# A change to a kernel

A Trainium2 kernel in Tile for eight cores. Each change is traced through the code before it is run; then its result is given, and at the end why.

## The inputs

From the reference program:

~~~python
kernel_name = 'mk_decoder_postln_d1_seqx_r8_ff77a2'
~~~

The reference program's inputs, by name, type and shape, before any split over the cores:

~~~text
x: bfloat16 [128, 64, 128]
ctx_1024: bfloat16 [128, 64, 128]
L0_attn_W_in: bfloat16 [384, 128]
L0_attn_W_out: bfloat16 [128, 128]
L0_attn_ln_g: bfloat16 [128]
L0_attn_ln_b: bfloat16 [128]
L0_xattn_ln1_g: bfloat16 [128]
L0_xattn_ln1_b: bfloat16 [128]
L0_xattn_ln2_g: bfloat16 [128]
L0_xattn_ln2_b: bfloat16 [128]
L0_xattn_Wq: bfloat16 [128, 1024]
L0_xattn_Wkv: bfloat16 [128, 2048]
L0_xattn_Wo: bfloat16 [1024, 128]
L0_ffn_W1: bfloat16 [8, 128, 512]
L0_ffn_b1: bfloat16 [8, 512]
L0_ffn_W2: bfloat16 [8, 512, 128]
L0_ffn_b2: bfloat16 [8, 128]
L0_ffn_Wg: bfloat16 [128, 8]
L0_ffn_bg: bfloat16 [8]
~~~

## The kernel

This version passes the check below.

~~~python
import numpy as np
import ml_dtypes
from concourse import mybir
FP = mybir.dt.float32
BF = mybir.dt.bfloat16
AF = mybir.ActivationFunctionType
ALU = mybir.AluOpType
AX = mybir.AxisListType
LAG = 6
NT = 8
EPS = 1e-5
TRUE_MAX = False
V_ON_DVE = (3,)
BLOCKS = [(0, 4), (4, 4)]
def input_shard_spec():
    ax = ("core_a", "core_b", "hbm")
    return {"x": (ax, None, None), "ctx_1024": (ax, None, None)}
def kernel(tc, ins, outs):
    with tc.nc.allow_low_precision(reason="bf16 matmul operands"):
        _body(tc, ins, outs)
def _tables():
    inv = 1.0 / 10000.0 ** (np.arange(0, 64, 2, dtype=np.float32) / 64)
    fr = np.arange(64, dtype=np.float32)[:, None] * inv[None, :]
    fr = np.repeat(fr, 2, axis=-1)
    sg = np.tile(np.array([-1.0, 1.0], np.float32), 32)
    cs = np.concatenate([np.cos(fr), np.sin(fr) * sg], axis=1)
    cs = np.concatenate([cs, cs], axis=0)
    blk = np.kron(np.eye(2), np.ones((64, 64)))
    eye = np.eye(128)
    return np.concatenate([eye, 2 * eye, blk, cs], axis=1).astype(ml_dtypes.bfloat16)
def _sel():
    s = np.zeros((16, 16, 128), np.float32)
    for j in range(16):
        s[j, j, :] = 1.0
    return s.reshape(16, 2048).astype(ml_dtypes.bfloat16)
def _body(tc, ins, outs):
    nc = tc.nc
    V, S, G, T = nc.vector, nc.scalar, nc.gpsimd, nc.tensor
    tab_d = nc.inline_tensor(_tables(), name="tab_const")
    sel_d = nc.inline_tensor(_sel(), name="sel_const")
    with (
        tc.sbuf_pool(name="const", bufs=1) as cp,
        tc.sbuf_pool(name="w2", bufs=2) as wp,
        tc.sbuf_pool(name="w3", bufs=3) as wp3,
        tc.sbuf_pool(name="w6", bufs=6) as wp6,
        tc.psum_pool(name="pb", bufs=4) as pb,
        tc.psum_pool(name="pm", bufs=4) as pm,
    ):
        xv = ins["x"].rearrange("b s d -> (b s) d").rearrange("(t p) d -> p t d", p=128)
        cv = ins["ctx_1024"].rearrange("b s d -> (b s) d").rearrange("(t p) d -> p t d", p=128)
        X = cp.tile([128, NT, 128], BF, name="X")
        C = cp.tile([128, NT, 128], BF, name="C")
        tab = cp.tile([128, 512], BF, name="tab")
        win = cp.tile([128, 3, 128], BF, name="win")
        vecA = cp.tile([2, 128], BF, name="vecA")
        vecB = cp.tile([4, 128], BF, name="vecB")
        wq = cp.tile([128, 1024], BF, name="wq")
        wkv = cp.tile([128, 2048], BF, name="wkv")
        wout = cp.tile([128, 128], BF, name="wout")
        for i, n in enumerate(["L0_attn_ln_g", "L0_attn_ln_b"]):
            nc.scalar.dma_start(out=vecA[i:i + 1, :], in_=ins[n][:].unsqueeze(0))
        nc.sync.dma_start(out=X[:, 0:2, :], in_=xv[:, 0:2, :])
        nc.sync.dma_start(out=tab[:], in_=tab_d[:, :])
        nc.sync.dma_start(out=win[:], in_=ins["L0_attn_W_in"].rearrange("(c p) d -> p c d", p=128))
        nc.sync.dma_start(out=X[:, 2:4, :], in_=xv[:, 2:4, :])
        nc.sync.dma_start(out=C[:, 0:2, :], in_=cv[:, 0:2, :])
        nc.sync.dma_start(out=wq[:], in_=ins["L0_xattn_Wq"][:, :])
        nc.sync.dma_start(out=wkv[:], in_=ins["L0_xattn_Wkv"][:, :])
        for i, n in enumerate(["L0_xattn_ln1_g", "L0_xattn_ln1_b", "L0_xattn_ln2_g", "L0_xattn_ln2_b"]):
            nc.scalar.dma_start(out=vecB[i:i + 1, :], in_=ins[n][:].unsqueeze(0))
        nc.sync.dma_start(out=wout[:], in_=ins["L0_attn_W_out"][:, :])
        nc.sync.dma_start(out=C[:, 2:4, :], in_=cv[:, 2:4, :])
        nc.sync.dma_start(out=X[:, 4:8, :], in_=xv[:, 4:8, :])
        nc.sync.dma_start(out=C[:, 4:8, :], in_=cv[:, 4:8, :])
        wo = cp.tile([128, 8, 128], BF, name="wo")
        nc.sync.dma_start(out=wo[:], in_=ins["L0_xattn_Wo"].rearrange("(p c) d -> p c d", c=8))
        if TRUE_MAX:
            sel = cp.tile([16, 16, 128], BF, name="sel")
            nc.sync.dma_start(out=sel[:].rearrange("p a b -> p (a b)"), in_=sel_d[:, :])
        wg = cp.tile([128, 8], BF, name="wg")
        nc.sync.dma_start(out=wg[:], in_=ins["L0_ffn_Wg"][:, :])
        bg = cp.tile([1, 8], BF, name="bg")
        nc.sync.dma_start(out=bg[:], in_=ins["L0_ffn_bg"][:].unsqueeze(0))
        b2 = cp.tile([8, 128], BF, name="b2")
        nc.sync.dma_start(out=b2[:], in_=ins["L0_ffn_b2"][:, :])
        b1r = cp.tile([8, 512], BF, name="b1r")
        nc.sync.dma_start(out=b1r[:], in_=ins["L0_ffn_b1"][:, :])
        w1 = cp.tile([128, 8, 512], BF, name="w1")
        nc.sync.dma_start(out=w1[:], in_=ins["L0_ffn_W1"].rearrange("e d f -> d e f"))
        w2 = cp.tile([128, 8, 4, 128], BF, name="w2")
        nc.sync.dma_start(out=w2[:], in_=ins["L0_ffn_W2"].rearrange("e (p c) d -> p e c d", c=4))
        idn, idn2, blk = tab[:, 0:128], tab[:, 128:256], tab[:, 256:384]
        cos, sin = tab[:, 384:448], tab[:, 448:512]
        nh = cp.tile([128, 16], FP, name="nh")
        V.memset(nh[:], -0.5)
        ones = cp.tile([128, 128], BF, name="ones")
        V.memset(ones[:], 1.0)
        NV = 8
        Vt = cp.tile([128, NV, 16, 66], BF, name="Vt")
        V.memset(Vt[:, :, :, 64:66], 1.0)
        X2T = cp.tile([128, NT * 128], BF, name="X2T")
        warm = cp.tile([128, 1], FP, name="warm")
        S.activation(warm[:], nh[:, 0:1], AF.Exp)
        def rstd(out, var, n, eps=EPS):
            ve = wp6.tile([128, 16], FP, name="ve")
            V.tensor_scalar(ve[:, 0:n], var, scalar1=eps, scalar2=None, op0=ALU.add)
            G.tensor_tensor(out, ve[:, 0:n], nh[:, 0:n], op=ALU.pow)
        col = cp.tile([128, 6], FP, name="col")
        winT = cp.tile([128, 384], BF, name="winT")
        woutT = cp.tile([128, 128], BF, name="woutT")
        KVT = cp.tile([128, 16, 128], BF, name="KVT")
        X1 = cp.tile([128, NT, 128], BF, name="X1")
        Mt = cp.tile([128, 16, 128], BF, name="Mt")
        def stats(src, n):
            mv = wp6.tile([128, 4, 2], FP, name="mv")
            for i in range(n):
                st = wp6.tile([128, 6], FP, name="st")
                V.bn_stats(st[:], src(i))
                V.bn_aggr(mv[:, i, :], st[:])
            return mv
        def lnapply(eng, out, src, mean, rs):
            eng.tensor_scalar(out, src, scalar1=mean, scalar2=rs, op0=ALU.subtract, op1=ALU.mult)
        def vec_cols(v, i0, n):
            pv = pm.tile([128, 8], BF, name="m")
            T.transpose(pv[:, 0:n], v[:], idn[0:n, 0:n])
            V.tensor_copy(col[:, i0:i0 + n], pv[:, 0:n])
        def win_prep():
            pw = pm.tile([128, 512], BF, name="m")
            for c in range(3):
                T.transpose(pw[:, c * 128:(c + 1) * 128], win[:, c, :], idn)
            V.tensor_copy(winT[:], pw[:, 0:384])
        def wout_prep():
            pw2 = pm.tile([128, 128], BF, name="m")
            T.transpose(pw2[:], wout[:], idn)
            S.copy(woutT[:], pw2[:])
        ops = []
        def at(when, fn):
            ops.append((when, len(ops), fn))
        class Rec:
            pass
        def stage1(g, T0):
            t0 = 2 * g
            r = Rec()
            first = g < 2
            def s_x():
                r.mv = stats(lambda i: X[:, t0 + i, :], 2)
                r.rs = wp.tile([128, 2], FP, name="rsx")
                rstd(r.rs[:], r.mv[:, 0:2, 1], 2)
            def s_c():
                r.mc = stats(lambda i: C[:, t0 + i, :], 2)
                r.rc = wp.tile([128, 2], FP, name="rsc")
                rstd(r.rc[:], r.mc[:, 0:2, 1], 2)
            def s_zx():
                r.z = wp.tile([128, 2, 128], BF, name="zx")
                for i in range(2):
                    lnapply(V if first else G, r.z[:, i, :], X[:, t0 + i, :], r.mv[:, i, 0:1], r.rs[:, i:i + 1])
            def s_zc():
                r.zc = wp.tile([128, 2, 128], BF, name="zc")
                for i in range(2):
                    lnapply(V if g == 0 else G, r.zc[:, i, :], C[:, t0 + i, :], r.mc[:, i, 0:1], r.rc[:, i:i + 1])
            def s_xt():
                p = pm.tile([128, 2, 128], BF, name="m")
                for i in range(2):
                    T.transpose(p[:, i, :], r.z[:, i, :], idn)
                r.xnT = wp.tile([128, 2, 128], BF, name="xnT")
                S.activation(r.xnT[:], p[:], AF.Identity, scale=col[:, 0:1], bias=col[:, 1:2])
                r.qkv = wp.tile([128, 2, 384], BF, name="qkv")
                r.ss = wp.tile([128, 2, 2], FP, name="ss")
                r.rn = wp.tile([128, 2, 2], FP, name="rn")
            def s_ct():
                pc = pm.tile([128, 2, 128], BF, name="m")
                for i in range(2):
                    T.transpose(pc[:, i, :], r.zc[:, i, :], idn)
                S.activation(KVT[:, 2 * t0:2 * t0 + 4, 0:64], pc[:].rearrange("p t (b k) -> p (t b) k", b=2), AF.Identity, scale=col[:, 2:3], bias=col[:, 3:4])
            def s_qkv(i):
                pq = pb.tile([128, 512], FP, name="b")
                T.matmul(pq[:, 0:384], lhsT=r.xnT[:, i, :], rhs=winT[:], start=True, stop=True)
                S.copy(r.qkv[:, i, :], pq[:, 0:384])
            def s_ss(i):
                for j in range(2):
                    sq = wp.tile([128, 128], BF, name="sq")
                    hv = r.qkv[:, i, j * 128:(j + 1) * 128]
                    V.tensor_tensor_reduce(out=sq[:], in0=hv, in1=hv, op0=ALU.mult, op1=ALU.add, scale=1.0, scalar=1e-6, accum_out=r.ss[:, i, j:j + 1])
            def s_rn():
                G.tensor_tensor(r.rn[:].rearrange("p a b -> p (a b)"), r.ss[:].rearrange("p a b -> p (a b)"), nh[:, 0:4], op=ALU.pow)
            def s_rot():
                qk4 = r.qkv[:, :, 0:256].rearrange("p t (q r) -> p t q r", q=2)[:, :, :, 0:64]
                t2 = wp.tile([128, 2, 2, 64], BF, name="t2")
                E = V
                sn2 = sin.rearrange("p (i two) -> p i two", two=2)
                src = qk4.rearrange("p t q (i two) -> p t q i two", two=2)
                dst = t2[:].rearrange("p t q (i two) -> p t q i two", two=2)
                for o in range(2):
                    E.tensor_tensor(dst[:, :, :, :, o], src[:, :, :, :, 1 - o], sn2[:, :, o].unsqueeze(1).unsqueeze(1).to_broadcast([128, 2, 2, 32]), op=ALU.mult)
                E.tensor_tensor(qk4, qk4, cos.unsqueeze(1).unsqueeze(1).to_broadcast([128, 2, 2, 64]), op=ALU.mult)
                E.tensor_tensor(qk4, qk4, t2[:], op=ALU.add)
            def s_kv():
                r.kvp = wp.tile([128, 2, 128], BF, name="kvp")
                for i in range(2):
                    V.scalar_tensor_tensor(r.kvp[:, i, :], in0=r.qkv[:, i, 128:256], scalar=r.rn[:, i, 1:2], in1=r.qkv[:, i, 256:384], op0=ALU.mult, op1=ALU.mult)
            def s_pa():
                r.pa = pm.tile([128, 2, 128], FP, name="m")
                T.matmul(r.pa[:].rearrange("p a b -> p (a b)"), lhsT=blk, rhs=r.kvp[:].rearrange("p a b -> p (a b)"), start=True, stop=True)
                r.y = wp.tile([128, 2, 128], BF, name="y")
                for i in range(2):
                    V.scalar_tensor_tensor(r.y[:, i, :], in0=r.qkv[:, i, 0:128], scalar=r.rn[:, i, 0:1], in1=r.pa[:, i, :], op0=ALU.mult, op1=ALU.mult)
            def s_yt():
                py = pm.tile([128, 2, 128], BF, name="m")
                for i in range(2):
                    T.transpose(py[:, i, :], r.y[:, i, :], idn)
                r.yT = wp.tile([128, 2, 128], BF, name="yT")
                S.copy(r.yT[:], py[:])
            def s_u():
                r.pu = pm.tile([128, 2, 128], FP, name="m")
                for i in range(2):
                    T.matmul(r.pu[:, i, :], lhsT=r.yT[:, i, :], rhs=woutT[:], start=True, stop=False)
                    T.matmul(r.pu[:, i, :], lhsT=idn2, rhs=X[:, t0 + i, :], start=False, stop=True)
                r.mu = stats(lambda i: r.pu[:, i, :], 2)
                ve2 = wp.tile([128, 2, 2], FP, name="ve2")
                V.tensor_scalar(ve2[:, 0, :], r.mu[:, 0:2, 1], scalar1=EPS, scalar2=None, op0=ALU.add)
                V.tensor_scalar(ve2[:, 1, :], r.mu[:, 0:2, 1], scalar1=1.0 + EPS, scalar2=EPS * EPS, op0=ALU.mult, op1=ALU.add)
                r.rs2 = wp.tile([128, 2, 2], FP, name="rs2")
                r.cc = wp.tile([128, 2], FP, name="cc")
                G.tensor_tensor(r.rs2[:].rearrange("p a b -> p (a b)"), ve2[:].rearrange("p a b -> p (a b)"), nh[:, 0:4], op=ALU.pow)
                G.tensor_tensor(r.cc[:], r.rs2[:, 0, :], r.rs2[:, 1, :], op=ALU.mult)
                G.tensor_tensor(r.cc[:], r.cc[:], ve2[:, 1, :], op=ALU.mult)
            def s_zl():
                r.zl = wp.tile([128, 2, 128], BF, name="zl")
                for i in range(2):
                    lnapply(V, r.zl[:, i, :], r.pu[:, i, :], r.mu[:, i, 0:1], r.rs2[:, 1, i:i + 1])
            def s_lt():
                pl = pm.tile([128, 2, 128], BF, name="m")
                for i in range(2):
                    T.transpose(pl[:, i, :], r.zl[:, i, :], idn)
                S.activation(KVT[:, 2 * t0:2 * t0 + 4, 64:128], pl[:].rearrange("p t (b k) -> p (t b) k", b=2), AF.Identity, scale=col[:, 4:5], bias=col[:, 5:6])
            def s_x1():
                for i in range(2):
                    G.tensor_scalar(X1[:, t0 + i, :], r.zl[:, i, :], scalar1=r.cc[:, i:i + 1], scalar2=None, op0=ALU.mult)
            if g == 0:
                T0 = 0
                plan = [(-20, s_x), (-18, s_zx), (-16, s_xt), (-15.8, s_c), (-15, lambda: s_qkv(0)), (-14.5, lambda: s_qkv(1)),
                        (-13.8, lambda: s_ss(0)), (-13, lambda: s_ss(1)), (-12.8, s_rn), (-12.7, s_rot), (-12.6, s_zc), (-10, s_kv), (-9, s_pa),
                        (-8.9, s_ct), (-7.5, s_yt), (-6, s_u), (-5.5, s_zl), (-5, s_lt), (2.5, s_x1)]
            elif g == 1:
                T0 = 0
                plan = [(-15.9, s_x), (-14, s_zx), (-13, s_xt), (-10.3, lambda: s_qkv(0)), (-9.8, lambda: s_qkv(1)),
                        (-5.95, lambda: s_ss(0)), (-5.94, lambda: s_ss(1)), (-5.9, s_rn), (-5.3, s_rot), (-4.5, s_kv), (-4.4, s_c), (-4.3, s_zc),
                        (0.5, s_pa), (1.5, s_yt), (2.2, s_ct), (2.5, s_u), (4, s_zl), (5, s_lt), (5.5, s_x1)]
            else:
                plan = [(0, s_x), (1.5, s_zx), (1.9, s_c), (4, s_xt), (4.2, s_zc), (5, lambda: s_qkv(0)), (6, lambda: s_qkv(1)),
                        (6.9, lambda: s_ss(0)), (7.4, lambda: s_ss(1)), (7.45, s_rn), (8.2, s_rot), (7.3, s_ct), (9.2, s_kv), (10, s_pa),
                        (11.5, s_yt), (13, s_u), (15, s_zl), (16, s_lt), (16.5, s_x1)]
            for (dt, fn) in plan:
                at(T0 + dt + 0.05, fn)
        qT = cp.tile([128, 8, 128], BF, name="qT")
        kT = cp.tile([128, 8, 128], BF, name="kT")
        def wm_t(src, dst, half):
            p = pm.tile([128, 4, 128], BF, name="m")
            for c in range(4):
                cc = 4 * half + c
                T.transpose(p[:, c, :], src[:, cc * 128:(cc + 1) * 128], idn)
            S.copy(dst[:, 4 * half:4 * half + 4, :], p[:])
        def wm_m(half):
            mv = Mt[:].rearrange("p (c two) d -> p c two d", two=2)
            pe = pb.tile([128, 4, 128], FP, name="b")
            pd = pb.tile([128, 4, 128], FP, name="b")
            for k in range(4):
                c = 4 * half + k
                T.matmul(pe[:, k, :], lhsT=qT[0:64, c, :], rhs=kT[0:64, c, :], start=True, stop=True)
                T.matmul(pd[:, k, :], lhsT=qT[64:128, c, :], rhs=kT[64:128, c, :], start=True, stop=True)
            S.copy(mv[:, 4 * half:4 * half + 4, 0, :], pe[:])
            S.copy(mv[:, 4 * half:4 * half + 4, 1, :], pd[:])
        X2 = cp.tile([128, NT, 128], BF, name="X2")
        gates = cp.tile([128, NT, 8], FP, name="gates")
        acc = cp.tile([128, NT, 128], FP, name="acc")
        tiles = {}
        def a_init(t):
            st = Rec()
            st.QK = wp3.tile([128, 2, 16, 64], BF, name="QK")
            if TRUE_MAX:
                st.mx = wp3.tile([128, 16], FP, name="mx")
            tiles[t] = st
        def a_qk(t, i):
            st = tiles[t]
            lT = KVT[:, 2 * t:2 * t + 2, 64:128]
            p = pb.tile([128, 4, 128], FP, name="b")
            for h in range(4):
                T.matmul(p[:, h, :], lhsT=Mt[:, i * 4 + h, :], rhs=lT, start=True, stop=True)
            S.copy(st.QK[:, :, i * 4:i * 4 + 4, :].rearrange("p b h q -> p h b q"), p[:].rearrange("p h (b q) -> p h b q", b=2))
        def a_v(t, i):
            b, n = i // 2, i % 2
            vs = (2 * t + b) % NV
            p = pb.tile([128, 512], FP, name="b")
            T.matmul(p[:], lhsT=KVT[:, 2 * t + b, :], rhs=wkv[:, 1024 + n * 512:1024 + (n + 1) * 512], start=True, stop=True)
            dst = Vt[:, vs, 8 * n:8 * n + 8, 0:64]
            src = p[:].rearrange("p (h d) -> p h d", h=8)
            if i in V_ON_DVE:
                V.tensor_copy(dst, src)
            else:
                S.copy(dst, src)
        def a_max(t, i):
            st = tiles[t]
            p = pb.tile([128, 4, 128], FP, name="b")
            for b in range(2):
                for k in range(2):
                    T.matmul(p[:, b * 2 + k, :], lhsT=st.QK[:, b, 4 * i + 2 * k:4 * i + 2 * k + 2, :], rhs=KVT[:, 2 * t + b, :], start=True, stop=True)
            V.reduce_max(st.mx[:, 4 * i:4 * i + 4], p[:], axis=AX.X)
        def a_maxT(t):
            st = tiles[t]
            nm = wp.tile([128, 16], BF, name="nm")
            V.tensor_scalar(nm[:], st.mx[:], scalar1=-1.0, scalar2=None, op0=ALU.mult)
            p = pm.tile([16, 128], BF, name="m")
            T.transpose(p[:], nm[:], idn)
            st.mT = wp3.tile([16, 128], BF, name="mT")
            V.tensor_copy(st.mT[:], p[:])
        def b_s(t, i):
            st = tiles[t]
            if i == 0:
                st.PT = wp.tile([128, 4, 2, 4, 64], BF, name="PT")
                st.On = wp.tile([128, 16, 64], BF, name="On")
            p = pb.tile([128, 2, 4, 64], FP, name="b")
            for b in range(2):
                T.matmul(p[:, b], lhsT=KVT[:, 2 * t + b, :], rhs=st.QK[:, b, 4 * i:4 * i + 4, :], start=True, stop=not TRUE_MAX)
                if TRUE_MAX:
                    for k in range(2):
                        T.matmul(p[:, b, 2 * k:2 * k + 2, :], lhsT=sel[:, i * 4 + b * 2 + k, :], rhs=st.mT[:], start=False, stop=(k == 1))
            S.activation(st.PT[:, i].rearrange("p b h q -> p (b h q)"), p[:].rearrange("p b h q -> p (b h q)"), AF.Exp, scale=0.125)
        def b_o(t, i):
            st = tiles[t]
            p = pm.tile([128, 4, 66], FP, name="m")
            for h in range(4):
                for b in range(2):
                    T.matmul(p[64 * b:64 * b + 64, h, 0:65], lhsT=st.PT[:, i, b, h, :], rhs=Vt[:, (2 * t + b) % NV, 4 * i + h, 0:65], start=True, stop=True)
            r = wp.tile([128, 4], FP, name="r")
            V.reciprocal(r[:], p[:, :, 64])
            V.tensor_tensor(st.On[:, 4 * i:4 * i + 4, :], p[:, :, 0:64], r[:].unsqueeze(2).to_broadcast([128, 4, 64]), op=ALU.mult)
        def c_piece(t, i):
            st = tiles[t]
            if i == 0:
                pt = pm.tile([128, 8, 128], BF, name="m")
                Of = st.On[:].rearrange("p h d -> p (h d)").rearrange("p (j c) -> p c j", c=8)
                for c in range(8):
                    T.transpose(pt[:, c, :], Of[:, c, :], idn)
                st.OT = wp.tile([128, 8, 128], BF, name="OT")
                V.tensor_copy(st.OT[:], pt[:])
            elif i == 1:
                st.pu = pm.tile([128, 128], FP, name="m")
                for c in range(8):
                    T.matmul(st.pu[:], lhsT=st.OT[:, c, :], rhs=wo[:, c, :], start=(c == 0), stop=False)
                T.matmul(st.pu[:], lhsT=idn, rhs=X1[:, t, :], start=False, stop=True)
                st.mv = stats(lambda _: st.pu[:], 1)
                st.rs = wp.tile([128, 1], FP, name="rso")
                rstd(st.rs[:], st.mv[:, 0, 1:2], 1)
            elif i == 2:
                lnapply(V, X2[:, t, :], st.pu[:], st.mv[:, 0, 0:1], st.rs[:])
            else:
                p2 = pm.tile([128, 128], BF, name="m")
                T.transpose(p2[:], X2[:, t, :], idn)
                V.tensor_copy(X2T[:, t * 128:(t + 1) * 128], p2[:])
        def toks(blkno, w):
            t0, nb = BLOCKS[blkno]
            return X2T[:, t0 * 128:(t0 + nb) * 128].rearrange("p (j w) -> p w j", w=nb)[:, w, :]
        rts = {}
        def r_logits(bi):
            t0, nb = BLOCKS[bi]
            rt = rts[bi] = Rec()
            pg = pm.tile([128, 4, 8], FP, name="m")
            for w in range(nb):
                T.matmul(pg[:, w, :], lhsT=toks(bi, w), rhs=wg[:], start=True, stop=False)
                T.matmul(pg[:, w, :], lhsT=ones[0:1, :], rhs=bg[:], start=False, stop=True)
            lg = rt.lg = wp.tile([128, 4, 8], FP, name="lg")
            V.tensor_copy(lg[:, 0:nb, :], pg[:, 0:nb, :])
            m8 = rt.m8 = wp.tile([128, 4, 8], FP, name="m8")
            for w in range(nb):
                V.max(out=m8[:, w, :], in_=lg[:, w, :])
            df = wp.tile([128, 4], FP, name="df")
            V.tensor_tensor(df[:, 0:nb], m8[:, 0:nb, 0], m8[:, 0:nb, 1], op=ALU.subtract)
            th = rt.th = wp.tile([128, 4], FP, name="th")
            S.activation(th[:, 0:nb], df[:, 0:nb], AF.Tanh, scale=0.5)
        def r_gates(bi):
            t0, nb = BLOCKS[bi]
            rt = rts[bi]
            lg, m8, th = rt.lg, rt.m8, rt.th
            g2 = wp.tile([128, 4], FP, name="g2")
            V.tensor_scalar(g2[:, 0:nb], th[:, 0:nb], scalar1=-0.5, scalar2=0.5, op0=ALU.mult, op1=ALU.add)
            eq = wp.tile([128, 4, 8], FP, name="eq")
            ge = wp.tile([128, 4, 8], FP, name="ge")
            def bc(ap):
                return ap.unsqueeze(2).to_broadcast([128, nb, 8])
            V.tensor_tensor(eq[:, 0:nb], lg[:, 0:nb], bc(m8[:, 0:nb, 0]), op=ALU.is_equal)
            V.tensor_tensor(ge[:, 0:nb], lg[:, 0:nb], bc(m8[:, 0:nb, 1]), op=ALU.is_ge)
            V.tensor_tensor(eq[:, 0:nb], eq[:, 0:nb], bc(th[:, 0:nb]), op=ALU.mult)
            V.tensor_tensor(eq[:, 0:nb], eq[:, 0:nb], bc(g2[:, 0:nb]), op=ALU.add)
            V.tensor_tensor(gates[:, t0:t0 + nb, :], eq[:, 0:nb], ge[:, 0:nb], op=ALU.mult)
            gb = rt.gb = wp.tile([128, 4, 8], BF, name="gb")
            V.tensor_copy(gb[:, 0:nb], gates[:, t0:t0 + nb, :])
        def r_gt(bi):
            t0, nb = BLOCKS[bi]
            rt = rts[bi]
            gb = rt.gb
            pgt = pm.tile([8, 4, 128], BF, name="m")
            for w in range(nb):
                T.transpose(pgt[:, w, :], gb[:, w, :], idn)
            gT = rt.gT = wp.tile([8, 4, 128], BF, name="gT")
            V.tensor_copy(gT[:, 0:nb], pgt[:, 0:nb])
        def r_acc(bi):
            t0, nb = BLOCKS[bi]
            gT = rts[bi].gT
            pz = pm.tile([128, 4, 128], FP, name="m")
            for w in range(nb):
                T.matmul(pz[:, w, :], lhsT=gT[:, w, :], rhs=b2[:], start=True, stop=False)
                T.matmul(pz[:, w, :], lhsT=toks(bi, w), rhs=idn, start=False, stop=True)
            V.tensor_copy(acc[:, t0:t0 + nb, :], pz[:, 0:nb])
        hs = {}
        def f_h(bi, e, c):
            t0, nb = BLOCKS[bi]
            n = nb * 128
            if c == 0:
                hs[bi, e] = wp3.tile([128, 4, 512], BF, name="hT")
            w1e = w1[:, e, :].rearrange("p (j c) -> p c j", c=4)
            p = pb.tile([128, 512], FP, name="b")
            T.matmul(p[:, 0:n], lhsT=w1e[:, c, :], rhs=X2T[:, t0 * 128:t0 * 128 + n], start=True, stop=True)
            S.activation(hs[bi, e][:, c, 0:n], p[:, 0:n], AF.Gelu, bias=b1c[:, c, e:e + 1])
        def f_y(bi, e, w):
            t0, nb = BLOCKS[bi]
            n = nb * 128
            py = pm.tile([128, 1, 128], FP, name="m")
            hv = hs[bi, e][:, :, 0:n].rearrange("p c (j w) -> p c w j", w=nb)
            for c in range(4):
                T.matmul(py[:, 0, :], lhsT=hv[:, c, w, :], rhs=w2[:, e, c, :], start=(c == 0), stop=(c == 3))
            t = t0 + w
            V.scalar_tensor_tensor(acc[:, t, :], in0=py[:, 0, :], scalar=gates[:, t, e:e + 1], in1=acc[:, t, :], op0=ALU.mult, op1=ALU.add)
        of = outs[0].rearrange("(r b) s d -> r (b s) d", r=8)
        fin = {}
        def f_stat(t):
            fin[t] = stats(lambda i: acc[:, t, :], 1)
        def f_norm(bi, w0, n):
            t0, nb = BLOCKS[bi]
            rs = wp3.tile([128, 4], FP, name="rsf")
            ve = wp6.tile([128, 16], FP, name="ve")
            for i in range(n):
                V.tensor_scalar(ve[:, i:i + 1], fin[t0 + w0 + i][:, 0, 1:2], scalar1=EPS, scalar2=None, op0=ALU.add)
            G.tensor_tensor(rs[:, 0:n], ve[:, 0:n], nh[:, 0:n], op=ALU.pow)
            X3 = cp.tile([128, n, 128], BF, name=f"X3_{bi}_{w0}")
            for i in range(n):
                t = t0 + w0 + i
                lnapply(V, X3[:, i, :], acc[:, t, :], fin[t][:, 0, 0:1], rs[:, i:i + 1])
            every = cp.tile([128, 8, n, 128], BF, name=f"every{bi}_{w0}")
            with tc.collective(replica_groups=[list(range(8))], shared_outs=[every[:]], sems=1) as cc:
                (recv,) = cc.sems
                inc = cc.remote_dma_broadcast_einops(every[:], X3[:], remote_sem=recv, repeat="R p t f -> S p R t f")
                cc.wait_inc(recv, inc, acquire=[every[:]])
            dst = of[:, t0 * 128:(t0 + nb) * 128, :].rearrange("r (p w) d -> p r w d", w=nb)[:, :, w0:w0 + n, :].rearrange("p r w d -> p r (w d)")
            nc.sync.dma_start(out=dst, in_=every[:].rearrange("p r w d -> p r (w d)"))
        b1c = cp.tile([128, 4, 8], FP, name="b1c")
        def bias1():
            p = pm.tile([128, 4, 8], BF, name="m")
            b1v = b1r[:].rearrange("e (p c) -> e c p", c=4)
            for c in range(4):
                T.transpose(p[:, c, :], b1v[:, c, :], idn[0:8, 0:8])
            V.tensor_copy(b1c[:], p[:])
        ET = mybir.EngineType
        LB = 2 if TRUE_MAX else 1
        at(-19.9, win_prep)
        at(-17.5, lambda: vec_cols(vecA, 0, 2))
        at(-12.5, lambda: wm_t(wq, qT, 0))
        at(-11.5, lambda: wm_t(wq, qT, 1))
        at(-10.5, wout_prep)
        at(-9.5, lambda: wm_t(wkv, kT, 0))
        at(-8.5, lambda: wm_t(wkv, kT, 1))
        at(-12.65, lambda: vec_cols(vecB, 2, 4))
        at(-6.5, lambda: wm_m(0))
        at(-5.5, lambda: wm_m(1))
        for g in range(4):
            stage1(g, (0, 0, -0.5, 7)[g])
        for t in range(NT):
            at(4 * t - 0.01, lambda t=t: a_init(t))
            for i in range(4):
                n = 4 * t + i
                at(n + 0.2, lambda t=t, i=i: a_qk(t, i))
                at(n + 0.6, lambda t=t, i=i: a_v(t, i))
                if TRUE_MAX:
                    at(n + 1.5, lambda t=t, i=i: a_max(t, i))
                m = n + 4 * LB
                at(m + 0.4, lambda t=t, i=i: b_s(t, i))
                at(m + 2.1, lambda t=t, i=i: b_o(t, i))
            if TRUE_MAX:
                at(4 * t + 6, lambda t=t: a_maxT(t))
            m = 4 * (t + LB)
            at(m + 6.7, lambda t=t: c_piece(t, 0))
            at(m + 8.7, lambda t=t: c_piece(t, 1))
            at(m + 10.7, lambda t=t: c_piece(t, 2))
            at(m + 11.7, lambda t=t: c_piece(t, 3))
        at(20.8, bias1)
        n = 4 * (NT + LB) - 0.05
        for bi, m in ((0, 4 * (4 + LB) + 9.4), (1, n + 11.4)):
            for d, fn in ((0, r_logits), (1, r_gates), (2.2, r_gt), (3.2, r_acc)):
                at(m + d * 0.8, lambda fn=fn, bi=bi: fn(bi))
        for bi, (t0, nb) in enumerate(BLOCKS):
            dt = 0.13 * nb
            for e in range(8):
                for c in range(4):
                    at(n, lambda bi=bi, e=e, c=c: f_h(bi, e, c))
                    if c < nb:
                        at(n + LAG * dt + 0.01, lambda bi=bi, e=e, c=c: f_y(bi, e, c))
                    n += dt
            m = n + (LAG - 4) * dt
            for w0 in range(0, nb, 2):
                at(m + (w0 + 1) * dt + 0.015, lambda bi=bi, w0=w0: (f_stat(BLOCKS[bi][0] + w0), f_stat(BLOCKS[bi][0] + w0 + 1)))
                at(m + (w0 + 1) * dt + 0.016, lambda bi=bi, w0=w0: f_norm(bi, w0, 2))
        ops.sort(key=lambda o: (o[0], o[1]))
        with tc.manual_schedule(engines={ET.PE, ET.Activation, ET.DVE, ET.Pool}):
            for (_, _, fn) in ops:
                fn()
~~~

## The check

Each version is built for the chip and then run in the instruction-level simulator with its race detector on. The run must end, and the outputs must be finite and agree with the reference within bounds. A version can fail by a data race, a semaphore race, a deadlock, NaN or inf, wrong values, a read of memory that it has not written, or a refusal by the build. The simulator fills memory that was never written with NaN and refuses most reads of bytes that still belong to an earlier tile. Tile gives a tile its slot at its first write; tiles of one tag take their slots in the order in which the code first writes them, while other ready work may be reordered; a deadlock over slots is found when the kernel is built.

## Change 1, to the kernel above

~~~diff
--- before.py
+++ after.py
@@ -7,6 +7,7 @@
 ALU = mybir.AluOpType
 AX = mybir.AxisListType
 LAG = 6
+M1 = 99
 NT = 8
 EPS = 1e-5
 TRUE_MAX = False
@@ -57,18 +58,18 @@
         wq = cp.tile([128, 1024], BF, name="wq")
         wkv = cp.tile([128, 2048], BF, name="wkv")
         wout = cp.tile([128, 128], BF, name="wout")
-        for i, n in enumerate(["L0_attn_ln_g", "L0_attn_ln_b"]):
-            nc.scalar.dma_start(out=vecA[i:i + 1, :], in_=ins[n][:].unsqueeze(0))
         nc.sync.dma_start(out=X[:, 0:2, :], in_=xv[:, 0:2, :])
         nc.sync.dma_start(out=tab[:], in_=tab_d[:, :])
         nc.sync.dma_start(out=win[:], in_=ins["L0_attn_W_in"].rearrange("(c p) d -> p c d", p=128))
+        for i, n in enumerate(["L0_attn_ln_g", "L0_attn_ln_b"]):
+            nc.sync.dma_start(out=vecA[i:i + 1, :], in_=ins[n][:].unsqueeze(0))
         nc.sync.dma_start(out=X[:, 2:4, :], in_=xv[:, 2:4, :])
         nc.sync.dma_start(out=C[:, 0:2, :], in_=cv[:, 0:2, :])
         nc.sync.dma_start(out=wq[:], in_=ins["L0_xattn_Wq"][:, :])
         nc.sync.dma_start(out=wkv[:], in_=ins["L0_xattn_Wkv"][:, :])
+        nc.sync.dma_start(out=wout[:], in_=ins["L0_attn_W_out"][:, :])
         for i, n in enumerate(["L0_xattn_ln1_g", "L0_xattn_ln1_b", "L0_xattn_ln2_g", "L0_xattn_ln2_b"]):
-            nc.scalar.dma_start(out=vecB[i:i + 1, :], in_=ins[n][:].unsqueeze(0))
-        nc.sync.dma_start(out=wout[:], in_=ins["L0_attn_W_out"][:, :])
+            nc.sync.dma_start(out=vecB[i:i + 1, :], in_=ins[n][:].unsqueeze(0))
         nc.sync.dma_start(out=C[:, 2:4, :], in_=cv[:, 2:4, :])
         nc.sync.dma_start(out=X[:, 4:8, :], in_=xv[:, 4:8, :])
         nc.sync.dma_start(out=C[:, 4:8, :], in_=cv[:, 4:8, :])
@@ -134,6 +135,8 @@
             T.transpose(pw2[:], wout[:], idn)
             S.copy(woutT[:], pw2[:])
         ops = []
+        def us(x):
+            return (x - 22.4) / 1.5
         def at(when, fn):
             ops.append((when, len(ops), fn))
         class Rec:
@@ -153,7 +156,7 @@
             def s_zx():
                 r.z = wp.tile([128, 2, 128], BF, name="zx")
                 for i in range(2):
-                    lnapply(V if first else G, r.z[:, i, :], X[:, t0 + i, :], r.mv[:, i, 0:1], r.rs[:, i:i + 1])
+                    lnapply(V if g < 2 else G, r.z[:, i, :], X[:, t0 + i, :], r.mv[:, i, 0:1], r.rs[:, i:i + 1])
             def s_zc():
                 r.zc = wp.tile([128, 2, 128], BF, name="zc")
                 for i in range(2):
@@ -180,9 +183,10 @@
                 for j in range(2):
                     sq = wp.tile([128, 128], BF, name="sq")
                     hv = r.qkv[:, i, j * 128:(j + 1) * 128]
-                    V.tensor_tensor_reduce(out=sq[:], in0=hv, in1=hv, op0=ALU.mult, op1=ALU.add, scale=1.0, scalar=1e-6, accum_out=r.ss[:, i, j:j + 1])
+                    V.tensor_tensor_reduce(out=sq[:], in0=hv, in1=hv, op0=ALU.mult, op1=ALU.add, scale=1.0, scalar=1e-6, accum_out=r.ss[:, j, i:i + 1])
             def s_rn():
-                G.tensor_tensor(r.rn[:].rearrange("p a b -> p (a b)"), r.ss[:].rearrange("p a b -> p (a b)"), nh[:, 0:4], op=ALU.pow)
+                for j in (1, 0):
+                    G.tensor_tensor(r.rn[:, j, :], r.ss[:, j, :], nh[:, 0:2], op=ALU.pow)
             def s_rot():
                 qk4 = r.qkv[:, :, 0:256].rearrange("p t (q r) -> p t q r", q=2)[:, :, :, 0:64]
                 t2 = wp.tile([128, 2, 2, 64], BF, name="t2")
@@ -197,13 +201,13 @@
             def s_kv():
                 r.kvp = wp.tile([128, 2, 128], BF, name="kvp")
                 for i in range(2):
-                    V.scalar_tensor_tensor(r.kvp[:, i, :], in0=r.qkv[:, i, 128:256], scalar=r.rn[:, i, 1:2], in1=r.qkv[:, i, 256:384], op0=ALU.mult, op1=ALU.mult)
+                    V.scalar_tensor_tensor(r.kvp[:, i, :], in0=r.qkv[:, i, 128:256], scalar=r.rn[:, 1, i:i + 1], in1=r.qkv[:, i, 256:384], op0=ALU.mult, op1=ALU.mult)
             def s_pa():
                 r.pa = pm.tile([128, 2, 128], FP, name="m")
                 T.matmul(r.pa[:].rearrange("p a b -> p (a b)"), lhsT=blk, rhs=r.kvp[:].rearrange("p a b -> p (a b)"), start=True, stop=True)
                 r.y = wp.tile([128, 2, 128], BF, name="y")
                 for i in range(2):
-                    V.scalar_tensor_tensor(r.y[:, i, :], in0=r.qkv[:, i, 0:128], scalar=r.rn[:, i, 0:1], in1=r.pa[:, i, :], op0=ALU.mult, op1=ALU.mult)
+                    V.scalar_tensor_tensor(r.y[:, i, :], in0=r.qkv[:, i, 0:128], scalar=r.rn[:, 0, i:i + 1], in1=r.pa[:, i, :], op0=ALU.mult, op1=ALU.mult)
             def s_yt():
                 py = pm.tile([128, 2, 128], BF, name="m")
                 for i in range(2):
@@ -221,9 +225,8 @@
                 V.tensor_scalar(ve2[:, 1, :], r.mu[:, 0:2, 1], scalar1=1.0 + EPS, scalar2=EPS * EPS, op0=ALU.mult, op1=ALU.add)
                 r.rs2 = wp.tile([128, 2, 2], FP, name="rs2")
                 r.cc = wp.tile([128, 2], FP, name="cc")
-                G.tensor_tensor(r.rs2[:].rearrange("p a b -> p (a b)"), ve2[:].rearrange("p a b -> p (a b)"), nh[:, 0:4], op=ALU.pow)
-                G.tensor_tensor(r.cc[:], r.rs2[:, 0, :], r.rs2[:, 1, :], op=ALU.mult)
-                G.tensor_tensor(r.cc[:], r.cc[:], ve2[:, 1, :], op=ALU.mult)
+                r.ve2 = ve2
+                G.tensor_tensor(r.rs2[:, 1, :], ve2[:, 1, :], nh[:, 0:2], op=ALU.pow)
             def s_zl():
                 r.zl = wp.tile([128, 2, 128], BF, name="zl")
                 for i in range(2):
@@ -234,22 +237,25 @@
                     T.transpose(pl[:, i, :], r.zl[:, i, :], idn)
                 S.activation(KVT[:, 2 * t0:2 * t0 + 4, 64:128], pl[:].rearrange("p t (b k) -> p (t b) k", b=2), AF.Identity, scale=col[:, 4:5], bias=col[:, 5:6])
             def s_x1():
+                G.tensor_tensor(r.rs2[:, 0, :], r.ve2[:, 0, :], nh[:, 0:2], op=ALU.pow)
+                G.tensor_tensor(r.cc[:], r.rs2[:, 0, :], r.rs2[:, 1, :], op=ALU.mult)
+                G.tensor_tensor(r.cc[:], r.cc[:], r.ve2[:, 1, :], op=ALU.mult)
                 for i in range(2):
                     G.tensor_scalar(X1[:, t0 + i, :], r.zl[:, i, :], scalar1=r.cc[:, i:i + 1], scalar2=None, op0=ALU.mult)
             if g == 0:
                 T0 = 0
-                plan = [(-20, s_x), (-18, s_zx), (-16, s_xt), (-15.8, s_c), (-15, lambda: s_qkv(0)), (-14.5, lambda: s_qkv(1)),
-                        (-13.8, lambda: s_ss(0)), (-13, lambda: s_ss(1)), (-12.8, s_rn), (-12.7, s_rot), (-12.6, s_zc), (-10, s_kv), (-9, s_pa),
-                        (-8.9, s_ct), (-7.5, s_yt), (-6, s_u), (-5.5, s_zl), (-5, s_lt), (2.5, s_x1)]
+                plan = [(us(11), s_x), (us(12.6), s_zx), (us(13.2), s_xt), (us(13.7), s_c), (us(14.2), lambda: s_qkv(0)), (us(14.6), lambda: s_qkv(1)),
+                        (us(15.1), lambda: s_ss(0)), (us(15.6), lambda: s_ss(1)), (us(15.9), s_rn), (us(16.1), s_rot), (us(17.0), s_kv), (us(17.1), s_pa),
+                        (us(17.2), s_zc), (us(17.9), s_ct), (us(18.5), s_yt), (us(19.0), s_u), (us(21.0), s_zl), (us(21.5), s_lt), (5.5, s_x1)]
             elif g == 1:
                 T0 = 0
-                plan = [(-15.9, s_x), (-14, s_zx), (-13, s_xt), (-10.3, lambda: s_qkv(0)), (-9.8, lambda: s_qkv(1)),
-                        (-5.95, lambda: s_ss(0)), (-5.94, lambda: s_ss(1)), (-5.9, s_rn), (-5.3, s_rot), (-4.5, s_kv), (-4.4, s_c), (-4.3, s_zc),
-                        (0.5, s_pa), (1.5, s_yt), (2.2, s_ct), (2.5, s_u), (4, s_zl), (5, s_lt), (5.5, s_x1)]
+                plan = [(us(13.1), s_x), (us(14.6), s_zx), (us(15.1), s_xt), (us(16.0), lambda: s_qkv(0)), (us(16.3), lambda: s_qkv(1)),
+                        (us(18.6), lambda: s_ss(0)), (us(18.7), lambda: s_ss(1)), (us(18.8), s_rn), (us(20.2), s_rot), (us(21.8), s_kv), (0.15, s_pa), (0.65, s_c),
+                        (0.9, s_yt), (0.95, s_zc), (1.5, s_u), (2.6, s_zl), (3.2, s_lt), (3.3, s_ct), (7.5, s_x1)]
             else:
                 plan = [(0, s_x), (1.5, s_zx), (1.9, s_c), (4, s_xt), (4.2, s_zc), (5, lambda: s_qkv(0)), (6, lambda: s_qkv(1)),
                         (6.9, lambda: s_ss(0)), (7.4, lambda: s_ss(1)), (7.45, s_rn), (8.2, s_rot), (7.3, s_ct), (9.2, s_kv), (10, s_pa),
-                        (11.5, s_yt), (13, s_u), (15, s_zl), (16, s_lt), (16.5, s_x1)]
+                        (11.5, s_yt), (13, s_u), (15, s_zl), (16, s_lt), (17.5, s_x1)]
             for (dt, fn) in plan:
                 at(T0 + dt + 0.05, fn)
         qT = cp.tile([128, 8, 128], BF, name="qT")
@@ -461,18 +467,18 @@
             V.tensor_copy(b1c[:], p[:])
         ET = mybir.EngineType
         LB = 2 if TRUE_MAX else 1
-        at(-19.9, win_prep)
-        at(-17.5, lambda: vec_cols(vecA, 0, 2))
-        at(-12.5, lambda: wm_t(wq, qT, 0))
-        at(-11.5, lambda: wm_t(wq, qT, 1))
-        at(-10.5, wout_prep)
-        at(-9.5, lambda: wm_t(wkv, kT, 0))
-        at(-8.5, lambda: wm_t(wkv, kT, 1))
-        at(-12.65, lambda: vec_cols(vecB, 2, 4))
-        at(-6.5, lambda: wm_m(0))
-        at(-5.5, lambda: wm_m(1))
+        at(us(11.8), win_prep)
+        at(us(12.0), lambda: vec_cols(vecA, 0, 2))
+        at(us(15.5), lambda: wm_t(wq, qT, 0))
+        at(us(16.6), lambda: wm_t(wq, qT, 1))
+        at(us(16.9), lambda: wm_t(wkv, kT, 0))
+        at(us(17.25), wout_prep)
+        at(us(17.3), lambda: vec_cols(vecB, 2, 4))
+        at(us(18.7), lambda: wm_t(wkv, kT, 1))
+        at(us(19.5), lambda: wm_m(0))
+        at(us(20.3), lambda: wm_m(1))
         for g in range(4):
-            stage1(g, (0, 0, -0.5, 7)[g])
+            stage1(g, (0, 0, 0.3, 8)[g])
         for t in range(NT):
             at(4 * t - 0.01, lambda t=t: a_init(t))
             for i in range(4):
@@ -510,5 +516,9 @@
                 at(m + (w0 + 1) * dt + 0.016, lambda bi=bi, w0=w0: f_norm(bi, w0, 2))
         ops.sort(key=lambda o: (o[0], o[1]))
         with tc.manual_schedule(engines={ET.PE, ET.Activation, ET.DVE, ET.Pool}):
-            for (_, _, fn) in ops:
+            for (when, _, fn) in ops:
+                if when < M1:
+                    fn()
+        for (when, _, fn) in ops:
+            if when >= M1:
                 fn()
~~~

### Trace

**Step 1. Hunks in order.**
- `M1 = 99`: a new constant.
- Loads: `vecA` and `vecB` move from `nc.scalar` to `nc.sync`, and `wout` now comes before `vecB`.
- `us(x) = (x - 22.4) / 1.5`: a helper for sort keys.
- `s_zx`: `first` becomes `g < 2`.
- `s_ss`, `s_rn`, `s_kv`, `s_pa`: `ss` and `rn` are indexed [j, i] instead of [i, j]; the pow is split in two.
- `s_u`, `s_x1`: the `rs2[:, 0]` pow and the two `cc` products move to `s_x1`; `ve2` is kept as `r.ve2`.
- Plans of g 0, g 1 and later g: new keys.
- Prep keys are rewritten; `stage1` offsets become `(0, 0, 0.3, 8)`.
- Tail: the op loop is split at `M1`.

**Step 2. Loads.** Do `vecA` and `vecB` still land before use? Both are tiles that Tile tracks, and the DMAs are emitted before any op. The transposes in `vec_cols` read `v[:]`, so each waits on all its row DMAs. Plain copies are legal on the SP queue. Closed.

**Step 3. `first`.** It was `g < 2` already, so the `s_zx` edit changes nothing.

**Step 4. The index swap.** `s_ss(i)` writes `r.ss[:, j, i:i + 1]`, with j = 0 for q and 1 for k. `s_rn` takes `r.ss[:, j, :]`, two columns, against `nh[:, 0:2]`, for j = 1 then 0. `s_kv` reads `r.rn[:, 1, i:i + 1]`, the k norm of tile i; `s_pa` reads `r.rn[:, 0, i:i + 1]`, the q norm. All four cells of both tiles are written before they are read, and the values match the old ones. The Pool operands are in SBUF.

**Step 5. `cc` and `ve2`.** `s_u` computes only `rs2[:, 1, :]`, which is what `s_zl` reads. `s_x1` fills `rs2[:, 0, :]` from `r.ve2[:, 0, :]`, then `cc`, and then uses it. Can the longer life of `ve2` with two slots lock? Keys of `s_u` to `s_x1`: g 0 from -2.22 to 5.55; g 1 from 1.55 to 7.55; g 2 from 13.35 to 17.85; g 3 from 21.05 to 25.55. At most two are alive, and g 2's first write comes after g 0's release in emission order. `zl` and `rs2` follow the same spans. No lock.

**Step 6. Prep order.** With `us` applied:
- `win_prep` is at -7.07 and `vec_cols(vecA)` at -6.93; g 0's `s_xt` is at -6.08, after both.
- `vec_cols(vecB)` is at -3.4; `s_ct` of g 0 is at -2.95.
- `wout_prep` is at -3.43; `s_u` of g 0 is at -2.22.
- `wm_m(0)` at -1.93 follows `wm_t(wq, qT, 0)` at -4.6 and `wm_t(wkv, kT, 0)` at -3.67.
- `wm_m(1)` at -1.4 follows -3.87 and -2.47.
- `s_lt` of g 0 is at -0.55, before `a_qk(0, 0)` at 0.2.

Within g 0, `s_c` at -5.75 precedes `s_zc` at -3.42. All first writes precede their reads here.

**Step 7. g 1.** It covers t 2 and 3, so KVT slots 4 to 7. Its chain is `s_kv` -0.35, `s_pa` 0.2, `s_c` 0.7, `s_yt` 0.95, `s_zc` 1.0, `s_u` 1.55, `s_zl` 2.65, `s_lt` 3.25, `s_ct` 3.35. The consumers `a_qk(2, 0)` at 8.2 and `a_v(2, 0)` at 8.6 come later. `zc` rotates with g 2's first write at 4.55, after g 0's last read. `pu` of g 1 lives from 1.55 to 2.65, with little else taking `pm` slots then. Closed.

**Step 8. g 2.** It takes `T0 = 0.3`, where it was -0.5. Each op is registered by `at(T0 + dt + 0.05, fn)`, so `s_lt` sits at 0.3 + 16 + 0.05 = 16.35. Before, it was 15.55. With t0 = 4 it writes `KVT[:, 2 * t0:2 * t0 + 4, 64:128]`, that is slots 8 to 11, columns 64 to 127.

Who reads these first? `at(n + 0.2, ... a_qk(t, i))` with t = 4, i = 0 gives n = 16, key 16.2. It uses `lT = KVT[:, 2 * t:2 * t + 2, 64:128]`, that is slots 8 and 9, columns 64 to 127.

So 16.2 sorts before 16.35. `ops.sort(key=lambda o: (o[0], o[1]))` puts `a_qk(4, 0)` first, and the loop calls `fn()` in that order.

**Step 9. Does anything else fill or order those bytes?** KVT comes from `cp` with one buffer and is never memset. The other writers of columns 64:128 are `s_lt` of g 0 (slots 0 to 3), g 1 (4 to 7) and g 3 (12 to 15). `s_ct` writes only columns 0:64. Tile derives dependencies from the traced order, so the later `s_lt` becomes a write after a read, not a source for the matmul. The four matmuls of `a_qk(4, 0)` therefore read unwritten SBUF. `a_qk(4, 1)` at 17.2 would be in order; only heads 0 to 3 of t 4 are affected.

**Step 10. g 3 and the rest.** With `T0 = 8`, `s_lt` is at 24.05 and `a_qk(6, 0)` at 24.2: in order. `s_ct` of g 2 is at 7.65 and of g 3 at 15.35, both before their `a_v`. X1 of g 2 at 17.85 precedes `c_piece(4, 1)` at 28.7, and of g 3 at 25.55 precedes `c_piece(6, 1)` at 36.7. The largest keys stay near 70, below 99, so the second loop runs nothing and the schedule block holds all ops.

**Step 11. Weighing.** No slot cycle was found that would stop the build. The fault of step 8 is fixed by the sort keys and holds on every schedule: a matmul reads KVT slots 8 and 9 before their only writer. The ordering is tracked, so no race is reported. The forecast is a read of never-written memory, with NaN from the same bytes as the other possible label.

Verdict before the run: it reads memory that it has not written, or goes out of bounds (chance of passing: 4 in 100).

### Result

The version read memory that it had not written, or went out of bounds.

~~~text
concourse.bass_interp.WorkerFailure: Worker process crashed during simulation: 1 (exit code 1), 2 (exit code 1), 3 (exit code 1), 4 (exit code 1), 5 (exit code 1), 6 (exit code 1), 7 (exit code 1), 8 (exit code 1)
Worker 1 raised RuntimeError: Attempt to read data for sbuf tensor KVT_164 (id: 30) accessed memory that's uninitialized
(The other workers' errors are in this exception's `raised`, and on stderr.)
~~~

## Trying a fix

Step 8 found it: `a_qk(4, 0)` at 16.2 reads slots 8 and 9 of `KVT`, the message's `KVT_164`, before g 2's `s_lt` at 16.35. The plan's `s_lt` key must drop below 15.85; moving only that key keeps the new offsets, and no other pair is inverted.

~~~diff
--- before.py
+++ after.py
@@ -256,5 +256,5 @@
                 plan = [(0, s_x), (1.5, s_zx), (1.9, s_c), (4, s_xt), (4.2, s_zc), (5, lambda: s_qkv(0)), (6, lambda: s_qkv(1)),
                         (6.9, lambda: s_ss(0)), (7.4, lambda: s_ss(1)), (7.45, s_rn), (8.2, s_rot), (7.3, s_ct), (9.2, s_kv), (10, s_pa),
-                        (11.5, s_yt), (13, s_u), (15, s_zl), (16, s_lt), (17.5, s_x1)]
+                        (11.5, s_yt), (13, s_u), (15, s_zl), (15.7, s_lt), (17.5, s_x1)]
             for (dt, fn) in plan:
                 at(T0 + dt + 0.05, fn)
~~~

`s_lt` of g 2 moves to 16.05, after `s_zl` at 15.35 and before `a_qk(4, 0)` at 16.2; for g 3 it is at 23.75, between 23.05 and 24.2. Its `pm` tile is released inside the same op, so no slot is held longer and no space is added. What remains is a second fault hidden by the early stop, such as a race in the moved loads or Pool work; the keys show none. Chance of passing: 93 in 100.

The patched version passed the check.

The run confirms that the later `s_lt` key was the fault and that no second one was hidden; the patched version was not run on a chip. The patch cures it: the writer now comes first, and the new offsets stay. It gives up only the later place of `s_lt`.

"The plan's `s_lt` key must drop below 15.85" is too strong: lowering g 2's offset below 0.15 would mend the order too.

## Why change 1 failed

In a list sorted by keys, the sort fixes the traced order, and dependencies follow that order, so a writer traced after its reader supplies nothing to it. Before the change, g 2's offset -0.5 protected these lines.

A chip would be harmed too (not run): by the code, the four matmuls take whatever bytes lie there, so the scores of heads 0 to 3 for t 4 are wrong.

The trace in hindsight. The forecast was right, and by the right cause. Step 8 decided it and holds on recount, as does its "Before, it was 15.55". Step 9 closes the other writers of columns 64 to 127 correctly. The patched version, which changes one key, passed and bears this out.

One side claim is false. Step 5: "`zl` and `rs2` follow the same spans". `zl` is first written in `s_zl`, so its spans start at -0.88, 2.65, 15.35 and 23.05, not at the keys of `s_u`; at most two are still alive, so its close stands. Step 11's "before their only writer" holds of columns 64 to 127 alone, since `s_ct` of g 2 writes columns 0 to 63 of slots 8 and 9; the verdict does not rest on it.

The result settles that the build found no slot cycle in this version, and that the read is reported as uninitialized memory, not as NaN. It does not name the matmul.

To carry over. When a change shifts keys in a list sorted by them, by a group's offset or one by one, recompute each shifted writer's key against the first reader of the same bytes, and each shifted reader's key against its writer, since here the traced order alone decides whether the reader gets that writer's data.
